# Transformer block with grouped attention, similarity-weighted convolution and routed low-rank FFN

A Trainium2 kernel in raw Bass, and a series of changes to it. Each change is traced through the code, then its result is given.

The kernel handles 32 images in two parts, each a software pipeline in which the five engines run their own instruction streams. `steps` unrolls the first and last steps and puts the middle ones in a two-step `Fori`, so `at_step` sites exist only where the step number is a Python integer. Part1 makes the projections, the attention and the cosine similarities, and starts the output projection. Part2 finishes the output projection and runs the convolution, the low-rank FFN and the normalisations. Many matmul operands are split into a high and a low F32R half, results pass through DRAM scratch and shared SBUF buffers, and counted semaphores order the engines and the DMAs inside each part.

## The inputs

The reference program's inputs, by name, type and shape:

~~~text
x: float32 [32, 128, 1024]
ctx_4096: float32 [32, 128, 1024]
L0_attn_wq: float32 [1024, 1024]
L0_attn_wk: float32 [256, 1024]
L0_attn_wv: float32 [256, 1024]
L0_attn_wo: float32 [1024, 1024]
L0_xattn_weight: float32 [128, 128, 3]
L0_ffn_A: float32 [8, 16, 1024]
L0_ffn_B: float32 [8, 1024, 16]
L0_ffn_Wr: float32 [8, 1024]
L0_ffn_br: float32 [8]
~~~

## The kernel

This version passes the check below. Parts that the changes do not touch are left out, as marked.

~~~python
from contextlib import ExitStack
import numpy as np
import concourse.bass as bass
from concourse import mybir
F32 = mybir.dt.float32
F32R = mybir.dt.float32r
ALU = mybir.AluOpType
ACT = mybir.ActivationFunctionType
AX = mybir.AxisListType
B, S, D = 32, 128, 1024
P = 128
KT = D // P
HEADS, KVH, DH = 32, 8, 32
NU = 2
NI = KVH // NU
NJ = HEADS // KVH
NC = NU * NJ
HALF = DH // 2
BANK = 512
KV = KVH * DH
NG = 3
SLOTS = NG * KT
R, H = 16, 8
HR = H * R
LOWW = HR + H
FFN_SCALE = float(H) * 2.0
LN_EPS = 1e-5
COS_EPS = 1e-8
MASKED = 1e30
TAPS = 3
CB = D // P
SIM_PAD = 16
SIM_TABLE = (0, 0, 1, 2, 2)
SB = 32
QB = S // SB
RUNS = [(-(-S * m // TAPS), S * (m + 1) // TAPS) for m in range(TAPS)]
EDGES = [RUNS[m][1] for m in range(TAPS - 1)]
assert [SIM_TABLE[2 * e + k] for e in range(2) for k in range(TAPS)] == \
    [(TAPS * c + k) // S for c in EDGES for k in range(TAPS)]
def after(t, per, k):
    return t * per + k
# ... lines 42 to 47 left out
def valid(t):
    return not isinstance(t, int) or 0 <= t < B
def at_step(t, n):
    return isinstance(t, int) and t == n
def steps(eng, step, first, last, lead, tail):
    lo, hi = first + lead, last - tail + 1
    assert lo % 2 == 0 and hi % 2 == 0
    for t in range(first, lo):
        step(t, t % 2)
    with eng.Fori(lo // 2, hi // 2) as i:
        step(i * 2, 0)
        step(i * 2 + 1, 1)
    for t in range(hi, last + 1):
        step(t, t % 2)
# ... lines 62 to 68 left out
def build(nc, xT, x, ctx_in, wqkv, wo, wx, wa, wb, br, rope, mask, ident, out):
    ot_dram = nc.dram_tensor("ot_scratch", [B, P, D], F32, kind="Internal").ap()
    cs_dram = nc.dram_tensor("cs_scratch", [B, 2, D], F32, kind="Internal").ap()
    sim_dram = nc.dram_tensor("sim_scratch", [B, len(SIM_TABLE), D + SIM_PAD], F32, kind="Internal").ap()
    with ExitStack() as both:
        weights = both.enter_context(nc.sbuf_tensor("weights", [P, 2 * NG * KT * BANK], F32R))
        raw = both.enter_context(nc.sbuf_tensor("raw", [P, 2, D], F32))
        halves = both.enter_context(nc.sbuf_tensor("halves", [P, 2, 2, KT, S], F32R))
        wo_ps = [both.enter_context(nc.psum_tensor(f"wo_ps{n}", [P, BANK], F32)) for n in range(2)]
        xn0 = both.enter_context(nc.sbuf_tensor("xn0", [P, D], F32))
        kept = both.enter_context(nc.sbuf_tensor("kept", [P, D // 4 + BANK], F32))
        att = both.enter_context(nc.sbuf_tensor("att", [P, TAPS, D], F32))
        handoff = (
            xn0, [both.enter_context(nc.semaphore(f"xn_in{n}")) for n in range(2)],
            [both.enter_context(nc.semaphore(f"o_in{n}")) for n in range(2)],
            both.enter_context(nc.semaphore("o_hi")),
            both.enter_context(nc.semaphore("o_lo")),
            both.enter_context(nc.semaphore("wo_done")),
            [both.enter_context(nc.semaphore(f"ot_out{n}")) for n in range(NU)],
            both.enter_context(nc.semaphore("ot_read")),
            both.enter_context(nc.semaphore("sim_made")),
            both.enter_context(nc.semaphore("sim_out")),
            both.enter_context(nc.semaphore("added0")),
            both.enter_context(nc.semaphore("counted0")),
            both.enter_context(nc.sbuf_tensor("y0", [P, D], F32)),
            both.enter_context(nc.sbuf_tensor("stats0", [P, 2, 6], F32)),
            both.enter_context(nc.sbuf_tensor("xn1", [P, D], F32)),
            (kept[:, 0:D // 4], kept[:, D // 4:]),
            att, [both.enter_context(nc.semaphore(f"att_in{n}")) for n in range(2)],
            both.enter_context(nc.semaphore("own_out")),
            both.enter_context(nc.sbuf_tensor("mv0", [P, 2], F32)),
            both.enter_context(nc.sbuf_tensor("moments", [P, 4, 3], F32)),
            both.enter_context(nc.sbuf_tensor("power", [P, 1], F32)),
            [both.enter_context(nc.semaphore(n)) for n in ("averaged0", "var_done0", "rstd_done0", "shifted0")])
# ... lines 103 to 107 left out
def part1(nc, ctx, weights, raw, halves, wo_ps, handoff, xT, ctx_in, wqkv, wo, wx, wb,
          rope, mask, ident, x, ot_dram, cs_dram, sim_dram):
    def sb(name, shape, dt=F32):
        return ctx.enter_context(nc.sbuf_tensor(name, shape, dt))
    def ps(name):
        return ctx.enter_context(nc.psum_tensor(name, [P, BANK], F32))
    def sem(name):
        return ctx.enter_context(nc.semaphore(name))
# ... lines 116 to 176 left out
    nb_done = sem("nb_done")
    summed = sem("summed")
    cs_out = sem("cs_out")
    held = sem("held")
    later_in = [sem(f"later_in{n}") for n in range(3)]
    later_hi = sem("later_hi")
    later_lo = [sem("later_lo_dve"), sem("later_lo_pool")]
    cs_in = sem("cs_in")
    cs_bound = sem("cs_bound")
    root = sem("root")
    cos_step = sem("cos_step")
    LAST = B + 1
    LEAD, TAIL = 4, 14
    FIRST = B // 2
    EARLY = B - 12
    PERIOD = SLOTS // NC
    AHEAD = 4
    BEHIND = 2
    MOVES = 16 * QB * (QB + 1) // 2
    STAGES = 8
    WARM = 3
    WK = 2
    GP = KT // WK
    PIECES = NG * GP
    HD = D // 2
    block = ctx.enter_context(nc.Block())
    def stage(n):
        u, i = divmod(n % 4, NI // WK)
        home = (blocks, pt)[n % STAGES // 4]
        return home[:, u, i * 2:(i + 1) * 2].rearrange("p k j i q -> p k (j i q)")
    def w_piece(n, part):
        return w_sb[:, part, n // GP, (n % GP) * WK:(n % GP + 1) * WK, :]
    wo_sb, wb_sb, wx_sb = later_weights(weights)
    LATER = KT + 2
    BY_POOL = (1, 3, 5, 8, 9)
# ... lines 212 to 224 left out
    QD = D // 4
    HALF_QD = QD // 2
# ... lines 227 to 237 left out
    def _(sp):
# ... lines 239 to 241 left out
        def load_ctx(t):
# ... lines 243 to 245 left out
            sp.dma_start(ctx_t[:], bass.AP(tensor=first.tensor, offset=first.offset,
                                           ap=[[CB * S, P], [1, (CB + 1) * S]])).then_inc(c_in, 16)
        def move_v(t, par):
            wait(sp, pv_done, after(t - 2, NU, NU))
            wait(sp, rope_read, after(t, NG, 1))
            sp.dma_start(v_t[:, par], v_new[:, par]).then_inc(v_in, 16)
        def move_p(a, u):
            if at_step(a, 0):
                sp.wait_ge(set_up, 3)
            wait(sp, turned, after(a, NC, NJ * (u + 1)))
            if u == 1:
# ... lines 257 to 271 left out
        def load_later(n):
# ... lines 273 to 277 left out
            elif n == 2:
                wait(sp, o_lo, 2)
            else:
                later_done(sp, max(m for m in range(n) if lands(m) == lands(n)))
            dst, arrived = landing[lands(n)], later_in[lands(n)]
            if n < KT:
                sp.dma_start(dst, wo[:, n, :]).then_inc(arrived, 16)
            elif n == KT + 1:
                sp.dma_start(dst, wb).then_inc(arrived, 16)
            else:
                sp.dma_start(dst[:, 0:TAPS * P], wx).then_inc(arrived, 16)
        def load_o(t):
            wait(sp, x_lo, 2 * (B - 1 + t))
# ... lines 291 to 295 left out
        def load_third_o():
            later_done(sp, KT)
            for u in range(NU):
                wait(sp, ot_out[u], after(2, 16, 16))
            sp.dma_start(raw[:, 0], ot_dram[2]).then_inc(o_in[0], 16)
        def load_sums(late):
            first, count = (FIRST, B - FIRST) if late else (0, FIRST)
            sq_sums, nb_sums = sim_parts(late)[0:2]
            sums = cs_dram[first, 0, 0:1]
            sp.wait_ge(cs_out, 16 * (B if late else EARLY))
            sp.wait_ge(summed, B if late else EARLY)
            for dst, at, width in ((sq_sums, 0, QD + 1), (nb_sums, D, QD)):
                sp.dma_start(dst, bass.AP(tensor=sums.tensor, offset=sums.offset + at,
                                          ap=[[2 * D, count], [QD, 4], [1, width]])).then_inc(cs_in, 16)
        def store_zeros():
            sp.wait_ge(set_up, 1)
            for row in range(2):
                sp.dma_start(sim_dram[:, row, 0:1], zero[0:B, :],
                             allow_slow_non_contiguous=True).then_inc(sim_out, 16)
        def store_sims(late):
            first, count = (FIRST, B - FIRST) if late else (0, FIRST)
            to_right, to_own = sim_parts(late)[3:5]
            sp.wait_ge(sim_made, 2 * late + 1)
            for n, shift in ((0, 1), (1, 1), (3, 0), (4, 0)):
                sp.dma_start(sim_row(sim_dram, n, shift, first, count), to_right).then_inc(sim_out, 16)
            sp.wait_ge(sim_made, 2 * late + 2)
            sp.dma_start(sim_row(sim_dram, 2, 0, first, count), to_own).then_inc(own_out, 16)
        sp.dma_start(xraw[:, 0], xT[0]).then_inc(x_in[0], 16)
        for n in range(PIECES):
# ... lines 325 to 334 left out
        def step(t, par):
# ... lines 336 to 379 left out
                load_later(3)
            if valid(a):
                move_p(a, 0)
            if at_step(t, B):
                load_later(9)
                load_third_o()
            if at_step(t, B - 2):
                load_later(0)
            if valid(b) and not at_step(t, LAST):
                store_first_half(b)
            if at_step(t, B):
                store_later_half(b)
            for n in range(len(RUNS) + 1):
                if at_step(t, EARLY + 6 + n):
                    if n == 0:
                        sp.wait_ge(own_out, 16)
                        sp.wait_ge(sim_out, 16 * 6)
                    start_att(sp, att, att_in[0], sim_dram, 0, 0, D, (n,))
            if at_step(t, B - 1):
                load_later(4)
                sp.dma_start(xn1[:], x[1]).then_inc(xn_in[1], 16)
        steps(sp, step, 0, LAST, LEAD, TAIL)
        sp.wait_ge(ot_out[1], 16 * (B - 1))
    @block.tensor
    def _(pe):
        def project(t, par, g, k):
            if g == 0 and k == 0:
                wait(pe, x_lo, after(t, 2, 2))
            if k == 0:
                wait(pe, rope_read, after(t, NG, g - 1))
            if isinstance(t, int) and t == 0 and k % WK == 0:
                pe.wait_ge(w_lo, g * GP + k // WK + 1)
# ... lines 412 to 414 left out
            if k == KT - 1:
                mm.then_inc(qkv_done, 1)
        def turn_k(t, par):
            wait(pe, roped, after(t, NG, 1))
            wait(pe, qt_in, after(t - 1, NU, NU))
            for u in range(NU):
                mm = pe.transpose(turn_ps[:, u * P:(u + 1) * P], kx[par][:, u * P:(u + 1) * P], id_t[:])
            mm.then_inc(k_turned, 1)
        def turn_q(t, u):
            wait(pe, roped, after(t, NG, 2 + u))
            if u == 1:
                wait(pe, qt_in, after(t, NU, 1))
# ... lines 427 to 454 left out
        def project_out(t, n, k):
            if n == 0 and k == 0:
                wait(pe, o_lo, 2 * (t + 1))
            if t == 0 and n == 0:
                later_done(pe, k)
            if t == 0 and k == 0:
                wait(pe, rope_read, after(B - 1, NG, n + 2))
            if t == 1 and k == 0:
                wait(pe, added0, n + 1)
# ... lines 464 to 466 left out
            if k == KT - 1:
                mm.then_inc(wo_done, 1)
        def step(t, par):
            a, b, c = t - 1, t - 2, t - 3
            if at_step(t, 0):
                pe.wait_ge(set_up, 2)
                for _ in range(WARM):
                    pe.matmul(s_ps[0][:], sm[:, 0, 0:P], sm[:, 0], start=True, stop=True)
                for s in range(SLOTS):
                    if s == 2 * KT + 3:
                        pe.wait_ge(consts_in, 48)
                        turn_k(0, 0)
                    project(0, 0, s // KT, s % KT)
                turn_q(0, 0)
                for k in range(AHEAD):
                    project(1, 1, 0, k)
                return
            for s in range(SLOTS):
                if valid(a):
                    if s % (NJ * PERIOD) == 1:
                        score(a, 1 - par, s // (NJ * PERIOD))
                    if s == 9:
                        turn_q(a, 1)
                if s == 1 and valid(c) and not at_step(t, LAST):
                    weigh(c, 1 - par, 1)
                if s == 1 + NJ * PERIOD and valid(b):
                    weigh(b, par, 0)
                if s == 17 and at_step(t, LAST):
                    for k in range(KT):
                        project_out(1, 0, k)
                if s == 17 and (at_step(t, B) or at_step(t, LAST)):
                    weigh(b, par, 1)
                if valid(t):
                    if s == 17:
                        turn_k(t, par)
                    if s == 22:
                        turn_q(t, 0)
                    if not (at_step(t, 1) and s < AHEAD):
                        project(t, par, s // KT, s % KT)
                if at_step(t, B) and s % PERIOD > 0:
                    project_out(0, s % PERIOD - 1, s // PERIOD)
        steps(pe, step, 0, LAST, LEAD, TAIL)
    @block.vector
    def _(dve):
        def rotate(t, par, g):
# ... lines 512 to 514 left out
            heads = width // DH
            wait(dve, qkv_done, after(t, NG, g + 1))
            wait(dve, roped, after(t, NG, g - 1))
            q3 = src[:, 0:width].rearrange("p (h d) -> p h d", d=DH)
            o1 = rot1[:, r, 0:width].rearrange("p (h d) -> p h d", d=DH)
# ... lines 520 to 560 left out
        def neighbours_of_second():
            dve.wait_ge(c_in, 16 * 2)
            dve.wait_ge(summed, 1)
            dve.tensor_tensor(nb[:], ctx_t[:, 0:D], ctx_t[:, S:S + D], ALU.mult).then_inc(nb_done, 2)
        def add_first(half):
            cols = slice(half * BANK, (half + 1) * BANK)
            dve.wait_ge(wo_done, half + 1)
            dve.wait_ge(xn_in[0], 16)
            dve.wait_ge(roped, NG * B)
            dve.tensor_tensor(y0[:, cols], wo_ps[half][:], xn0[:, cols], ALU.add).then_inc(added0, 1)
            dve.wait_ge(added0, half + 1)
            dve.bn_stats(stats0[:, half], y0[:, cols]).then_inc(counted0, 1)
        def low_third_out():
            dve.wait_ge(o_hi, 3)
            hi, lo = (halves[:, 0, part].rearrange("p t s -> p (t s)") for part in range(2))
            dve.tensor_tensor(lo, raw[:, 0], hi.bitcast(F32), ALU.subtract).then_inc(o_lo, 2)
        def average_first():
            averaged0, var_done0 = first_steps[0:2]
            dve.wait_ge(counted0, 2)
            dve.bn_aggr(mv0[:], stats0[:]).then_inc(averaged0, 1)
            dve.wait_ge(averaged0, 1)
            dve.tensor_scalar(moments[:, 2, 0:1], mv0[:, 0:1], -1.0, None, ALU.mult)
            dve.tensor_scalar(moments[:, 0, 0:1], mv0[:, 1:2], LN_EPS, None, ALU.add).then_inc(var_done0, 1)
        def bound_sums(late):
            sums, _, norm = sim_parts(late)[0:3]
            dve.wait_ge(cs_in, 32 * (late + 1))
            dve.tensor_scalar(norm, sums, COS_EPS * COS_EPS, None, ALU.max).then_inc(cs_bound, 1)
        def invert_norms(late, lo, hi):
            norm = sim_parts(late)[2][:, lo:hi]
            dve.wait_ge(root, late + 1)
            dve.reciprocal(norm, norm).then_inc(cos_step, 1)
        def pair_norms(late):
            norm, to_right, to_own = sim_parts(late)[2:5]
            dve.wait_ge(cos_step, 4 * late + 2)
            dve.tensor_tensor(to_right, norm[:, 0:QD], norm[:, 1:QD + 1], ALU.mult).then_inc(cos_step, 1)
            dve.tensor_tensor(to_own, norm[:, 0:QD], norm[:, 0:QD], ALU.mult).then_inc(cos_step, 1)
        def cosines(late):
            sums, mults, _, to_right, to_own = sim_parts(late)
            dve.wait_ge(cos_step, 4 * late + 3)
            dve.tensor_tensor(to_right, to_right, mults, ALU.mult).then_inc(sim_made, 1)
            dve.wait_ge(cos_step, 4 * late + 4)
            dve.tensor_tensor(to_own, to_own, sums[:, 0:QD], ALU.mult).then_inc(sim_made, 1)
        for n in range(PIECES):
            dve.wait_ge(w_hi, n + 1)
            dve.tensor_tensor(w_piece(n, 1), stage(n), w_piece(n, 0).bitcast(F32), ALU.subtract).then_inc(w_lo, 1)
            if n == 2 * GP - 1:
                dve.wait_ge(consts_in, 48)
# ... lines 608 to 610 left out
        def step(t, par):
            a, b = t - 1, t - 2
            if at_step(t, 0):
                dve.wait_ge(x_hi, 2)
                dve.tensor_tensor(xs[:, 1, 1], xraw[:, 1], xs[:, 1, 0].bitcast(F32), ALU.subtract).then_inc(x_lo, 2)
                return
            for p in range(NC):
# ... lines 618 to 652 left out
                    bound_sums(True)
                if at_step(t, B) and p in (2, 4, 5):
                    low_later(p + 2)
                if at_step(t, B) and p == 7:
                    add_first(0)
            if at_step(t, LAST):
                add_first(1)
                average_first()
                invert_norms(True, 0, HALF_QD)
                invert_norms(True, HALF_QD, QD + 1)
                pair_norms(True)
                cosines(True)
                low_third_out()
        steps(dve, step, 0, LAST, LEAD, TAIL)
    @block.scalar
    def _(act):
        def high_x(t, par):
            wait(act, x_in[par], arrivals(t, par))
            wait(act, qkv_done, after(t - 2, NG, NG))
            nc.scalar.copy(xs[:, par, 0], xraw[:, par]).then_inc(x_hi, 1)
        def square(t):
            wait(act, c_in, after(t, 16, 16))
            wait(act, cs_out, after(t, 16, 0))
            for j in range(CB):
                cols = slice(j * S, (j + 1) * S)
                ins = nc.scalar.activation(sq[:, cols], ctx_t[:, cols], ACT.Square, accum_out=csum[:, 0, j:j + 1])
            ins.then_inc(sq_done, 1)
        def copy_q(t, u):
            wait(act, q_turned, after(t, NU, u + 1))
            wait(act, scored, after(t - 1, NU, u + 1))
            nc.scalar.copy(qt[:, u], turn_ps[:]).then_inc(qt_in, 1)
        def copy_k(t, par):
            wait(act, k_turned, after(t, 1, 1))
            wait(act, scored, after(t - 2, NU, NU))
            nc.scalar.copy(kt[:, par], turn_ps[:, 0:KV]).then_inc(kt_in, 1)
        def exponent(a, c):
            wait(act, masked, after(a, NC, c + 1))
# ... lines 690 to 696 left out
        def read_ot(a, u):
            wait(act, pv_done, after(a, NU, u + 1))
            if at_step(a, B - 1):
                if u == 0:
                    act.wait_ge(added0, 2)
                nc.scalar.copy((ot_first, ot_last)[u], pv_ps[:]).then_inc(ot_read, 1)
                return
            wait(act, ot_out[u], after(a, 16, 0))
            nc.scalar.copy(ot[:, u], pv_ps[:]).then_inc(ot_read, 1)
        def move_last_row():
            qb = QB - 1
# ... lines 708 to 712 left out
        def high_later(n):
            act.wait_ge(qkv_done, after(B - 1, NG, min(n // (KT // 2), 2) + 1))
            parts = later_parts(n)
            arrived = [m for m in range(n + 1) if lands(m) == lands(n)]
            act.wait_ge(later_in[lands(n)], 16 * sum(len(later_parts(m)) for m in arrived))
            for src, hi, _ in parts:
                ins = nc.scalar.copy(hi, src)
            ins.then_inc(later_hi, 1)
        high_x(0, 0)
        for n in range(PIECES):
            act.wait_ge(w_in[n % STAGES], 16 * (n // STAGES + 1))
            nc.scalar.copy(w_piece(n, 0), stage(n)).then_inc(w_hi, 1)
        def load_fourth_o():
            act.wait_ge(o_lo, 4)
            for u in range(NU):
                act.wait_ge(ot_out[u], 16 * 4)
            act.dma_start(raw[:, 1], ot_dram[3]).then_inc(o_in[1], 16)
        def take_root(late):
            norm = sim_parts(late)[2]
            act.wait_ge(cs_bound, late + 1)
            nc.scalar.activation(norm, norm, ACT.Sqrt).then_inc(root, 1)
        def high_out(t):
            act.wait_ge(o_in[t % 2], 16 * (t // 2 + 1))
            if t < 2:
                act.wait_ge(qkv_done, after(B - 2 + t, NG, NG))
            else:
                act.wait_ge(wo_done, 2 * (t - 1))
            nc.scalar.copy(halves[:, t % 2, 0].rearrange("p t s -> p (t s)"), raw[:, t % 2]).then_inc(o_hi, 1)
        def step(t, par):
            a, b, c = t - 1, t - 2, t - 3
            if at_step(t, 0):
                copy_k(0, 0)
                high_x(1, 1)
                square(0)
                copy_q(0, 0)
                return
            if valid(t) and not at_step(t, 1):
                square(t)
            for p in range(NC):
                if p == 7 and at_step(t, LAST):
                    move_last_row()
                if p == 3 and valid(a):
                    copy_q(a, 1)
                if p == 2 and valid(t + 1):
                    high_x(t + 1, 1 - par)
                if p == 3 and valid(c) and not at_step(t, LAST):
                    read_ot(c, 1)
                if p == 5 and valid(b) and not at_step(t, LAST):
                    read_ot(b, 0)
                if p == 7 and at_step(t, LAST):
                    read_ot(b, 0)
                    high_later(9)
                    load_fourth_o()
                    high_out(2)
                if p == 5 and at_step(t, EARLY):
                    take_root(False)
                if p == 7 and (at_step(t, B) or at_step(t, LAST)):
                    read_ot(b, 1)
                if p == 6 and valid(t):
                    copy_k(t, par)
                if p == 7 and valid(t):
                    copy_q(t, 0)
                if valid(a):
                    exponent(a, p)
                if at_step(t, 1) and p == 3:
                    square(1)
# ... lines 779 to 796 left out
    def _(pool):
        def low_x(t, par, half):
            k = slice(half * KT // 2, (half + 1) * KT // 2)
            wait(pool, x_hi, after(t, 1, 1))
            pool.tensor_tensor(xs[:, par, 1, k], xraw[:, par, k], xs[:, par, 0, k].bitcast(F32),
                               ALU.subtract).then_inc(x_lo, 1)
        def neighbour(t, half):
            lo, hi = half * HD, (half + 1) * HD
            wait(pool, c_in, after(t, 16, 16))
            wait(pool, summed, after(t - 1, 1, 1))
            pool.tensor_tensor(nb[:, lo:hi], ctx_t[:, lo:hi], ctx_t[:, lo + S:hi + S], ALU.mult).then_inc(nb_done, 1)
        def add_k(t, par):
            r = par % 2
            wait(pool, rope_read, after(t, NG, 1))
            wait(pool, k_turned, after(t - 1, 1, 1))
            pool.tensor_tensor(kx[par], rot1[:, r, 0:KV], rot2[:, r, 0:KV], ALU.add).then_inc(roped, 1)
        def add_q(t, par, u):
            r = (par + 1 + u) % 2
            wait(pool, rope_read, after(t, NG, 2 + u))
            wait(pool, q_turned, after(t - 1, NU, u + 1))
            pool.tensor_tensor(qn[u][:], rot1[:, r], rot2[:, r], ALU.add).then_inc(roped, 1)
        def scale(a, c):
            wait(pool, inverted, after(a, NC, c + 1))
            wait(pool, turned, after(a, NC, c - 1))
            pool.tensor_tensor(pn[:, c % 2].rearrange("p (i s) -> p i s", i=NI),
                               pexp[:, c % 2].rearrange("p (i s) -> p i s", i=NI),
                               prec[:, c % 2].unsqueeze(2).broadcast_to([P, NI, S]), ALU.mult).then_inc(scaled, 1)
        def invert_root_first():
            _, var_done0, rstd_done0, shifted0 = first_steps
# ... lines 826 to 828 left out
            pool.tensor_tensor(moments[:, 3, 0:1], moments[:, 2, 0:1], moments[:, 1, 0:1], ALU.mult).then_inc(shifted0, 1)
        pool.memset(zero[:], 0.0).then_inc(set_up, 1)
        pool.memset(sm[:, 0], 0.0).then_inc(set_up, 1)
        pool.memset(power[:], -0.5)
        low_x(0, 0, 0)
# ... lines 834 to 839 left out
        def low_out(t, half):
            cols = slice(half * HD, (half + 1) * HD)
            pool.wait_ge(o_hi, t + 1)
            hi, lo = (halves[:, t, part].rearrange("p t s -> p (t s)")[:, cols] for part in range(2))
            pool.tensor_tensor(lo, raw[:, t, cols], hi.bitcast(F32), ALU.subtract).then_inc(o_lo, 1)
        def step(t, par):
            a, b = t - 1, t - 2
            if at_step(t, 0):
                add_k(0, 0)
                pool.wait_ge(w_lo, PIECES - STAGES + STAGES // 2)
                pool.memset(pt[:], 0.0).then_inc(set_up, 1)
                add_q(0, 0, 0)
                neighbour(0, 0)
                neighbour(0, 1)
                return
            for p in range(NC):
                if p == 3 and valid(t):
                    add_k(t, par)
                if p == 5 and valid(t):
                    add_q(t, par, 0)
                if p == 0 and valid(a):
                    add_q(a, 1 - par, 1)
                if p == 0 and valid(b):
                    scale(b, NC - 1)
                if p > 0 and valid(a):
                    scale(a, p - 1)
                if p in (2, 3) and valid(t + 1):
                    low_x(t + 1, 1 - par, p - 2)
                if at_step(t, 1) and p in (6, 7):
                    neighbour(2, p - 6)
                if p in (5, 7) and valid(t + 1) and not at_step(t, 1):
                    neighbour(t + 1, (p - 5) // 2)
                if at_step(t, B - 1):
                    if p in (3, 4):
                        low_out(0, p - 3)
                    if p in (6, 7):
                        low_later(1 + 2 * (p - 6))
                if at_step(t, B) and p in (3, 6):
                    low_later(p + 2)
                if at_step(t, B) and p == 7:
                    low_out(1, 0)
            if at_step(t, LAST):
                low_out(1, 1)
                invert_root_first()
                low_later(9)
        steps(pool, step, 0, LAST, LEAD, TAIL)
def start_att(sp, att, arrived, sim_dram, t, lo, hi, parts=range(len(RUNS) + 1)):
    cols, width = slice(lo, hi), hi - lo
    for n in parts:
        if n < len(RUNS):
            (first, last), row = RUNS[n], (0, 2, 3)[n]
            sp.dma_start(att[first:last, :, cols],
                         sim_dram[t, row, cols].unsqueeze(0).unsqueeze(0).broadcast_to([last - first, TAPS, width])
                         ).then_inc(arrived, 16)
        else:
            rows = sim_dram[t, 0:TAPS, cols]
            both_edges = bass.AP(tensor=rows.tensor, offset=rows.offset,
                                 ap=[[2 * (D + SIM_PAD), 2]] + [list(d) for d in rows.ap])
            sp.dma_start(att[EDGES[0]:EDGES[1] + 1:EDGES[1] - EDGES[0], :, cols], both_edges).then_inc(arrived, 16)
def sim_row(sim_dram, n, shift, first, count):
    row = sim_dram[first, n, 0:1]
    return bass.AP(tensor=row.tensor, offset=row.offset + shift,
                   ap=[[len(SIM_TABLE) * (D + SIM_PAD), count], [D // 4, 4], [1, D // 4]])
def part2(nc, ctx, weights, raw, halves, wo_ps, handoff, x, wa, br, ident, ot_dram, sim_dram, out):
    def sb(name, shape, dt=F32):
        return ctx.enter_context(nc.sbuf_tensor(name, shape, dt))
    def ps(name):
        return ctx.enter_context(nc.psum_tensor(name, [P, BANK], F32))
    def sem(name):
        return ctx.enter_context(nc.semaphore(name))
    wo_sb, wb_sb, wx_sb = later_weights(weights)
    wx_sb = wx_sb.rearrange("p l (k o) -> p l k o", k=TAPS)
    PB = 3
# ... lines 913 to 976 left out
    LAST = B + 2
    LEAD, TAIL = 6, 5
    UNITS = 2 * TAPS
    SLOTS2 = 2 * KT
    CONV_AT = (13, 13, 13, 20, 20, 20)
    FIRST_CONV_AT = (15, 16, 17, 18, 19, 20)
    LOWCHAIN = 2
    WARM = 8
# ... lines 985 to 992 left out
    def third_y(t):
        return yz[1] if at_step(t, B - 1) else y3
# ... lines 995 to 1022 left out
        def step(t, par):
            if at_step(t, 0):
                sp.wait_ge(ot_read, NU * B)
                sp.dma_start(ot_dram[B - 1, :, BANK:D], ot_last).then_inc(ot_out[1], 16)
            if at_step(t, 4):
                sp.wait_ge(ot_out[1], 16 * B)
                sp.wait_ge(sim_out, 16 * 10)
            if at_step(t, 1):
                sp.wait_ge(own_out, 16 * 2)
                sp.wait_ge(ot_out[0], 16 * B)
            if valid(t + 2) and not at_step(t, 0) and not at_step(t, 1):
                load_o(t + 2, par)
            if valid(t + 1) and not at_step(t, 0):
                load_xn(t + 1, 1 - par)
            if valid(t) and not at_step(t, 0):
                load_att(t, 0)
            if at_step(t, 1):
                sp.dma_start(id_t[:], ident).then_inc(consts_in, 16)
                sp.dma_start(br_t[:], br).then_inc(consts_in, 16)
                sp.dma_start(wa_t[:], wa).then_inc(consts_in, 16)
            if valid(t - 3):
                wait(sp, normed[2], after(t - 3, 1, 1))
                if at_step(t - 3, B - 1):
                    sp.dma_start(out[t - 3, :, 0:BANK], res[:, 1 - par, 0:BANK]).then_inc(stored[1 - par], 16)
                    sp.wait_ge(late_normed, 1)
                    sp.dma_start(out[t - 3, :, BANK:D], res[:, 1 - par, BANK:D]).then_inc(last_stored, 16)
                else:
                    sp.dma_start(out[t - 3], res[:, 1 - par]).then_inc(stored[1 - par], 16)
            if valid(t) and not at_step(t, 0):
                load_att(t, 1)
# ... lines 1053 to 1121 left out
        def step(t, par):
            o, c, f, z = t, t - 1, t - 2, t - 3
            for s in range(SLOTS2):
                if valid(z):
                    if s == 1:
                        turn_low(z)
                    if s == 4:
                        expand(z)
                for m in range(UNITS):
                    if valid(f) and conv_at(f)[m] == s + SLOTS2:
                        convolve(f, m)
                    if valid(c) and conv_at(c)[m] == s:
                        convolve(c, m)
                if valid(f):
                    if s == 12:
                        turn_x2(f, par, 0)
                        turn_x2(f, par, 1)
                    if s == 14:
                        reduce_rank(f)
                if valid(o) and not at_step(o, 0) and not (at_step(o, 1) and s < KT):
                    project(o, par, s // KT, s % KT)
# ... lines 1143 to 1159 left out
        carry_x2(B - 2, 0, 1)
        turn_low(B - 2)
        turn_x2(B - 1, 1, 0)
        turn_x2(B - 1, 1, 1)
        reduce_rank(B - 1)
        expand(B - 2)
        turn_low(B - 1)
        expand(B - 1)
    @block.vector
    def _(dve):
        dve.memset(x1[:, :, 0:1], 0.0).then_inc(set_up, 1)
        dve.memset(x1[:, :, D + 1:D + 2], 0.0).then_inc(set_up, 1)
        dve.wait_ge(set_up, 2)
        def add(t, par, n, half):
            cols = slice(half * BANK, (half + 1) * BANK)
            if n == 0:
                wait(dve, wo_done, after(t, 2, half + 1))
                if half == 0:
                    wait(dve, xn_in[par], arrivals(t, par))
                dst = yz[0][:, cols]
                ins = dve.tensor_tensor(dst, wo_ps[half][:], xn[par][:, cols], ALU.add)
            elif n == 1:
                wait(dve, conv_done, after(t, UNITS, TAPS * (half + 1)))
                wait(dve, normed[1], after(t - 1, 1, 1))
                dst = yz[1][:, cols]
                ins = dve.tensor_tensor(dst, conv_ps[half][:], x1[:, par, 1 + half * BANK:1 + (half + 1) * BANK], ALU.add)
            else:
                wait(dve, ffn_done, after(t, 2, half + 1))
                if at_step(t, B - 1):
                    dve.wait_ge(normed[1], B)
                else:
                    wait(dve, normed[2], after(t - 1, 1, 1))
                dst = third_y(t)[:, cols]
                ins = dve.scalar_tensor_tensor(dst, ffn_place(t)[half][:], FFN_SCALE, x2[:, par, cols], ALU.mult, ALU.add)
            ins.then_inc(added[n], 1)
# ... lines 1195 to 1217 left out
        def multiply(t, par, m):
            h, k = divmod(m, TAPS)
            if m == 0:
                wait(dve, att_in[0], after(t, 64, 64))
            elif k == 0:
                wait(dve, att_in[1], after(t, 64, 0))
            if own_home(t, m):
                wait(dve, o_lo, 2 * ((m - PB) // 2 + B - 1))
            else:
                wait(dve, prod_lo, after(t, UNITS, m - PB + 1))
# ... lines 1228 to 1233 left out
        def rest_last(m):
            dve.wait_ge(prod_hi, after(B - 1, UNITS, m + 1))
            dve.tensor_tensor(prods_home(B - 1, m, 1), prod_home(B - 1, m), prods_home(B - 1, m, 0).bitcast(F32),
                              ALU.subtract).then_inc(last_lo, 1)
        def make_part():
            dve.wait_ge(consts_in, 48)
# ... lines 1240 to 1269 left out
        def step(t, par):
            c, f, z = t - 1, t - 2, t - 3
            if valid(c):
                if not at_step(c, 0):
                    add(c, 1 - par, 0, 1)
                    count(c, 0, 1)
            if valid(z):
                low_lt(z)
            if valid(c) and not at_step(c, 0):
                average(c, 0)
            if valid(z):
                add(z, 1 - par, 2, 0)
                add(z, 1 - par, 2, 1)
            if valid(c):
                multiply(c, 1 - par, 0)
            if valid(f):
                add(f, par, 1, 1)
                count(f, 1, 1)
                average(f, 1)
            if valid(c):
                multiply(c, 1 - par, 1)
            if valid(z):
                count(z, 2, 0)
                count(z, 2, 1)
                average(z, 2)
            if valid(c):
                multiply(c, 1 - par, 2)
            if valid(t) and not at_step(t, 0):
                add(t, par, 0, 0)
                count(t, 0, 0)
            if valid(c):
                multiply(c, 1 - par, 3)
                multiply(c, 1 - par, 4)
                add(c, 1 - par, 1, 0)
                count(c, 1, 0)
            if valid(f):
                route(f)
            if valid(c):
                multiply(c, 1 - par, 5)
            if valid(f):
                gate_low(f)
# ... lines 1311 to 1350 left out
    def _(act):
        def high_o(t, par):
            wait(act, o_in[par], arrivals(t, par))
            wait(act, wo_done, after(t - 2, 2, 2))
            nc.scalar.copy(os_t[:, par, 0].rearrange("p t s -> p (t s)"), oraw[:, par]).then_inc(o_hi, 1)
        def high_prod(t, m):
            wait(act, prod_done, after(t, UNITS, m + 1))
            if own_home(t, m):
                wait(act, wo_done, 2 * ((m - PB) // 2 + B - 1))
            else:
                wait(act, conv_done, after(t, UNITS, m - PB + 1))
            nc.scalar.copy(prods_home(t, m, 0), prod_home(t, m)).then_inc(prod_hi, 1)
        def halves_of(t):
            return ((0, BANK), (BANK, D)) if at_step(t, B - 1) else ((0, D),)
        def normalise1(t, par):
            wait(act, shifted[0], after(t, 1, 1))
            for lo, hi in halves_of(t):
                ins = nc.scalar.activation(x1[:, par, 1 + lo:1 + hi], yz[0][:, lo:hi], ACT.Identity, bias=shift[0][:],
                                           scale=rstd[0][:])
                if hi < D:
                    ins.then_inc(first_normed, 1)
            ins.then_inc(normed[0], 1)
# ... lines 1373 to 1389 left out
        def high_lt(t):
            wait(act, low_turned, after(t, 1, 1))
            if at_step(t, B - 1):
                wait(act, wo_done, 2 * B)
            else:
                wait(act, ffn_done, after(t - 1, 2, 2))
            nc.scalar.copy(lt_home(t, 0), ffn_place(t)[1][:, 0:S]).then_inc(lt_hi, 1)
        def scale_out(t, half):
            cols = slice(half * BANK, (half + 1) * BANK)
# ... lines 1399 to 1405 left out
                cols = slice(half * BANK, (half + 1) * BANK if third(t) < 2 else D)
                src = ffn_out(t)[half][:] if at_step(t, B - 2) else third_y(t)[:, cols]
                ins = nc.scalar.activation(res[:, par, cols], src, ACT.Identity, bias=shift[third(t)][:],
                                           scale=rstd[third(t)][:])
            ins.then_inc(normed[2], 1)
        def step(t, par):
            c, f, z = t - 1, t - 2, t - 3
            early = not at_step(t, 0) and not at_step(t, 1)
            if valid(t + 1) and early:
                high_o(t + 1, 1 - par)
            if valid(z):
                high_lt(z)
            if valid(c):
                normalise1(c, 1 - par)
                high_prod(c, 0)
                high_prod(c, 1)
            if valid(f):
                normalise2(f, par)
            if valid(c):
                high_prod(c, 2)
            if valid(z):
                normalise3(z, 1 - par)
            if valid(f):
                copy_x2(f, 0)
            if valid(c):
                high_prod(c, 3)
            if valid(f):
                copy_x2(f, 1)
            if valid(c):
                high_prod(c, 4)
            if valid(f):
                gates(f)
            if valid(c):
                high_prod(c, 5)
# ... lines 1440 to 1463 left out
    def _(pool):
        def low_o(t, par, half):
            cols = slice(half * D // 2, (half + 1) * D // 2)
            wait(pool, o_hi, after(t, 1, 1))
            hi, lo = (os_t[:, par, part].rearrange("p t s -> p (t s)")[:, cols] for part in range(2))
            pool.tensor_tensor(lo, oraw[:, par, cols], hi.bitcast(F32), ALU.subtract).then_inc(o_lo, 1)
        def invert_root(t, n):
            own = third(t) if n == 2 else n
            wait(pool, var_done[n], after(t, 1, 1))
            if own == n:
                wait(pool, normed[n], after(t - 1, 1, 1))
            pool.tensor_tensor(rstd[own][:], var[own][:], power[:], ALU.pow).then_inc(rstd_done[n], 1)
            pool.wait_ge(rstd_done[n], after(t, 1, 1))
            pool.tensor_tensor(shift[own][:], nmean[own][:], rstd[own][:], ALU.mult).then_inc(shifted[n], 1)
        def low_prod(t, m):
            wait(pool, prod_hi, after(t, UNITS, m + 1))
            pool.tensor_tensor(prods[:, m % PB, 1], prod[:, m % PB], prods[:, m % PB, 0].bitcast(F32),
                               ALU.subtract).then_inc(prod_lo, 1)
        def add_out(t, par, half):
            cols = slice(half * BANK, (half + 1) * BANK)
            pool.wait_ge(scaled_out, 2 * (t - B + 3) + half + 1)
            pool.tensor_tensor(third_y(t)[:, cols], third_y(t)[:, cols], x2[:, par, cols], ALU.add).then_inc(summed_out, 1)
        def step(t, par):
            c, f, z = t - 1, t - 2, t - 3
            early = not at_step(t, 0) and not at_step(t, 1)
            if valid(c) and not at_step(c, 0):
                invert_root(c, 0)
            if valid(t + 1) and early:
                low_o(t + 1, 1 - par, 0)
            if valid(c):
                low_prod(c, 0)
            if valid(f):
                invert_root(f, 1)
            if valid(c):
                low_prod(c, 1)
            if valid(z):
                invert_root(z, 2)
            if valid(c):
                low_prod(c, 2)
            if valid(t + 1) and early:
                low_o(t + 1, 1 - par, 1)
            if valid(c):
                for m in range(3, UNITS):
                    low_prod(c, m)
# ... lines 1508 to 1524 left out
def kernel(**inputs):
# ... lines 1526 to 1549 left out
    args = [nc.dram_tensor(k, v.shape, mybir.dt.from_np(v.dtype), kind="ExternalInput").ap()
            for k, v in arrays.items()]
    out = nc.dram_tensor("out", (B, S, D), F32, kind="ExternalOutput").ap()
# ... lines 1553 to 1556 left out
~~~

## The check

Each version is built for the chip and then run in the instruction-level simulator with its race detector on. The run must end, and the outputs must be finite and agree with the reference within bounds. A version can fail by a data race (a PSUM bank conflict among them), a semaphore race, a deadlock, NaN or inf, wrong values, a read of memory that it has not written, or a refusal by the build. The simulator fills memory that was never written with NaN and refuses most reads of bytes that still belong to an earlier tile.

## Change 1, to the kernel above

~~~diff
--- before.py
+++ after.py
@@ -389,12 +389,10 @@
                 store_first_half(b)
             if at_step(t, B):
                 store_later_half(b)
-            for n in range(len(RUNS) + 1):
-                if at_step(t, EARLY + 6 + n):
-                    if n == 0:
-                        sp.wait_ge(own_out, 16)
-                        sp.wait_ge(sim_out, 16 * 6)
-                    start_att(sp, att, att_in[0], sim_dram, 0, 0, D, (n,))
+            if at_step(t, EARLY + 6):
+                sp.wait_ge(own_out, 16)
+                sp.wait_ge(sim_out, 16 * 6)
+                start_att(sp, att, att_in[0], sim_dram, 0, 0, D)
             if at_step(t, B - 1):
                 load_later(4)
                 sp.dma_start(xn1[:], x[1]).then_inc(xn_in[1], 16)
~~~

The four DMAs that fill att for the first image, formerly issued one per step from EARLY + 6 on, are all issued at step EARLY + 6. Two things are to be checked: whether the waits on own_out and sim_out cover every sim_dram row that start_att reads, and whether att_in[0] reaches 64 only when all of att has landed.

For image 0, `start_att` reads rows 0, 2 and 3 of `sim_dram`, and its edge piece reads rows 0 to 2 and 2 to 4, columns 0 to 1023. `store_zeros` writes column 0 of rows 0 and 1 with two DMAs. `store_sims(False)` writes rows 0, 1, 3 and 4 with four, so `sim_out` is 16 * 6 once all six have landed. Row 2 goes out on `own_out`, worth 16. The late stores wait for `sim_made` at 3, which takes `cosines(True)` at `LAST`. Both waits stand before the single `start_att` call at step 26, so all five rows are covered.

The default `parts` gives four DMAs. They fill partitions 0 to 41, 43 to 84, 86 to 127, and then 42 and 85: all 128, none twice. Each adds 16 to `att_in[0]`, and `multiply` waits for 64 for image 0. The Trainium skill's page "DMA: Bandwidth & Descriptors" states that only the full 16 of a DMA means its data has landed. A sum of 64 needs the full 16 of all four, whatever their order.

Verdict: it passes the check.

Result: the version passed the check.

## Change 2, on top of change 1

~~~diff
--- before.py
+++ after.py
@@ -186,9 +186,9 @@
     root = sem("root")
     cos_step = sem("cos_step")
     LAST = B + 1
-    LEAD, TAIL = 4, 14
-    FIRST = B // 2
-    EARLY = B - 12
+    LEAD, TAIL = 4, 10
+    FIRST = 3 * B // 4
+    EARLY = B - 8
     PERIOD = SLOTS // NC
     AHEAD = 4
     BEHIND = 2
@@ -568,10 +568,6 @@
             dve.tensor_tensor(y0[:, cols], wo_ps[half][:], xn0[:, cols], ALU.add).then_inc(added0, 1)
             dve.wait_ge(added0, half + 1)
             dve.bn_stats(stats0[:, half], y0[:, cols]).then_inc(counted0, 1)
-        def low_third_out():
-            dve.wait_ge(o_hi, 3)
-            hi, lo = (halves[:, 0, part].rearrange("p t s -> p (t s)") for part in range(2))
-            dve.tensor_tensor(lo, raw[:, 0], hi.bitcast(F32), ALU.subtract).then_inc(o_lo, 2)
         def average_first():
             averaged0, var_done0 = first_steps[0:2]
             dve.wait_ge(counted0, 2)
@@ -660,7 +656,6 @@
                 invert_norms(True, HALF_QD, QD + 1)
                 pair_norms(True)
                 cosines(True)
-                low_third_out()
         steps(dve, step, 0, LAST, LEAD, TAIL)
     @block.scalar
     def _(act):
@@ -730,12 +725,9 @@
             act.wait_ge(cs_bound, late + 1)
             nc.scalar.activation(norm, norm, ACT.Sqrt).then_inc(root, 1)
         def high_out(t):
-            act.wait_ge(o_in[t % 2], 16 * (t // 2 + 1))
-            if t < 2:
-                act.wait_ge(qkv_done, after(B - 2 + t, NG, NG))
-            else:
-                act.wait_ge(wo_done, 2 * (t - 1))
-            nc.scalar.copy(halves[:, t % 2, 0].rearrange("p t s -> p (t s)"), raw[:, t % 2]).then_inc(o_hi, 1)
+            act.wait_ge(o_in[t], 16)
+            act.wait_ge(qkv_done, after(B - 2 + t, NG, NG))
+            nc.scalar.copy(halves[:, t, 0].rearrange("p t s -> p (t s)"), raw[:, t]).then_inc(o_hi, 1)
         def step(t, par):
             a, b, c = t - 1, t - 2, t - 3
             if at_step(t, 0):
@@ -761,7 +753,6 @@
                     read_ot(b, 0)
                     high_later(9)
                     load_fourth_o()
-                    high_out(2)
                 if p == 5 and at_step(t, EARLY):
                     take_root(False)
                 if p == 7 and (at_step(t, B) or at_step(t, LAST)):
@@ -881,19 +872,15 @@
                 invert_root_first()
                 low_later(9)
         steps(pool, step, 0, LAST, LEAD, TAIL)
-def start_att(sp, att, arrived, sim_dram, t, lo, hi, parts=range(len(RUNS) + 1)):
+def start_att(sp, att, arrived, sim_dram, t, lo, hi):
     cols, width = slice(lo, hi), hi - lo
-    for n in parts:
-        if n < len(RUNS):
-            (first, last), row = RUNS[n], (0, 2, 3)[n]
-            sp.dma_start(att[first:last, :, cols],
-                         sim_dram[t, row, cols].unsqueeze(0).unsqueeze(0).broadcast_to([last - first, TAPS, width])
-                         ).then_inc(arrived, 16)
-        else:
-            rows = sim_dram[t, 0:TAPS, cols]
-            both_edges = bass.AP(tensor=rows.tensor, offset=rows.offset,
-                                 ap=[[2 * (D + SIM_PAD), 2]] + [list(d) for d in rows.ap])
-            sp.dma_start(att[EDGES[0]:EDGES[1] + 1:EDGES[1] - EDGES[0], :, cols], both_edges).then_inc(arrived, 16)
+    for (first, last), row in zip(RUNS, (0, 2, 3)):
+        sp.dma_start(att[first:last, :, cols],
+                     sim_dram[t, row, cols].unsqueeze(0).unsqueeze(0).broadcast_to([last - first, TAPS, width])
+                     ).then_inc(arrived, 16)
+    rows = sim_dram[t, 0:TAPS, cols]
+    both_edges = bass.AP(tensor=rows.tensor, offset=rows.offset, ap=[[2 * (D + SIM_PAD), 2]] + [list(d) for d in rows.ap])
+    sp.dma_start(att[EDGES[0]:EDGES[1] + 1:EDGES[1] - EDGES[0], :, cols], both_edges).then_inc(arrived, 16)
 def sim_row(sim_dram, n, shift, first, count):
     row = sim_dram[first, n, 0:1]
     return bass.AP(tensor=row.tensor, offset=row.offset + shift,
@@ -1167,7 +1154,6 @@
     def _(dve):
         dve.memset(x1[:, :, 0:1], 0.0).then_inc(set_up, 1)
         dve.memset(x1[:, :, D + 1:D + 2], 0.0).then_inc(set_up, 1)
-        dve.wait_ge(set_up, 2)
         def add(t, par, n, half):
             cols = slice(half * BANK, (half + 1) * BANK)
             if n == 0:
@@ -1413,6 +1399,8 @@
                 high_o(t + 1, 1 - par)
             if valid(z):
                 high_lt(z)
+            if at_step(t, 1):
+                high_o(2, 0)
             if valid(c):
                 normalise1(c, 1 - par)
                 high_prod(c, 0)
@@ -1481,11 +1469,15 @@
             cols = slice(half * BANK, (half + 1) * BANK)
             pool.wait_ge(scaled_out, 2 * (t - B + 3) + half + 1)
             pool.tensor_tensor(third_y(t)[:, cols], third_y(t)[:, cols], x2[:, par, cols], ALU.add).then_inc(summed_out, 1)
+        pool.wait_ge(set_up, 2)
         def step(t, par):
             c, f, z = t - 1, t - 2, t - 3
             early = not at_step(t, 0) and not at_step(t, 1)
             if valid(c) and not at_step(c, 0):
                 invert_root(c, 0)
+            if at_step(t, 1):
+                low_o(2, 0, 0)
+                low_o(2, 0, 1)
             if valid(t + 1) and early:
                 low_o(t + 1, 1 - par, 0)
             if valid(c):
~~~

TAIL becomes 10, FIRST and EARLY become 24, the third O is split by part2's high_o and low_o, and the set_up wait moves from the Vector to the Pool engine. Two things are to be checked: whether o_hi and o_lo reach the counts their waiters expect for the third O, and whether multiply reads the edge columns of x1 only after both memsets have completed.

`high_out(0)` and `high_out(1)` bring `o_hi` to 2, and `high_o(2, 0)` makes it 3, the count that `low_o(2, 0, half)` waits for. The four `low_out` calls give `o_lo` 4, which `load_fourth_o` asks for, and the two `low_o` halves make 6. The counts hold.

The Vector engine memsets columns 0 and 1025 of `x1`. Its step 1 skips `add` and `average` for image 0, so `multiply(c, 1 - par, 0)` comes next, and its first tap takes in column 0. The wait on `set_up` stands on Pool. `normalise1` of image 0 waits for `shifted[0]`, which `invert_root_first` raises before Pool reaches that wait. Behind it Pool raises `o_lo`, at 6 against the at least 62 of `multiply`'s `own_home` branch, and `prod_lo`, which follows a finished product.

Only program order joins memset and read. The Trainium skill's page "VectorE: DVE Perf Modes" calls that unsafe without a semaphore, though one intervening op sufficed in its measurements. The second memset is one, so the detector's rule is what breaks: a data race on `x1`.

Verdict: it fails with a data race.

Result: the version failed with a data race.

~~~text
RaceCondition: Single-core race (core 0)
READ(x1) without proper synchronization with prior op WRITE(x1) which is DVE instruction #2857, but this READ is only synchronized with DVE instructions through #2856.
Prior Instruction I-8219 : DVE Memset out=[dt.float32@x1_set:[[2052, 128], [1026, 2]]] mode=Const constant=0  update:S[set_up2]++1
Current Instruction I-8223 : DVE TensorTensor wait:S[normed0]>=1 out=[dt.float32@prod_set:[[1536, 128], [1, 512]]] in=[dt.float32@att_set:[[3072, 128], [1, 512]], dt.float32@x1_set:[[2052, 128], [1, 512]]] op=AluOpType.mult  update:S[prod_done]++1
~~~

## Change 3, on top of change 1

~~~diff
--- before.py
+++ after.py
@@ -186,9 +186,9 @@
     root = sem("root")
     cos_step = sem("cos_step")
     LAST = B + 1
-    LEAD, TAIL = 4, 14
-    FIRST = B // 2
-    EARLY = B - 12
+    LEAD, TAIL = 4, 10
+    FIRST = 3 * B // 4
+    EARLY = B - 8
     PERIOD = SLOTS // NC
     AHEAD = 4
     BEHIND = 2
@@ -568,10 +568,6 @@
             dve.tensor_tensor(y0[:, cols], wo_ps[half][:], xn0[:, cols], ALU.add).then_inc(added0, 1)
             dve.wait_ge(added0, half + 1)
             dve.bn_stats(stats0[:, half], y0[:, cols]).then_inc(counted0, 1)
-        def low_third_out():
-            dve.wait_ge(o_hi, 3)
-            hi, lo = (halves[:, 0, part].rearrange("p t s -> p (t s)") for part in range(2))
-            dve.tensor_tensor(lo, raw[:, 0], hi.bitcast(F32), ALU.subtract).then_inc(o_lo, 2)
         def average_first():
             averaged0, var_done0 = first_steps[0:2]
             dve.wait_ge(counted0, 2)
@@ -660,7 +656,6 @@
                 invert_norms(True, HALF_QD, QD + 1)
                 pair_norms(True)
                 cosines(True)
-                low_third_out()
         steps(dve, step, 0, LAST, LEAD, TAIL)
     @block.scalar
     def _(act):
@@ -730,12 +725,9 @@
             act.wait_ge(cs_bound, late + 1)
             nc.scalar.activation(norm, norm, ACT.Sqrt).then_inc(root, 1)
         def high_out(t):
-            act.wait_ge(o_in[t % 2], 16 * (t // 2 + 1))
-            if t < 2:
-                act.wait_ge(qkv_done, after(B - 2 + t, NG, NG))
-            else:
-                act.wait_ge(wo_done, 2 * (t - 1))
-            nc.scalar.copy(halves[:, t % 2, 0].rearrange("p t s -> p (t s)"), raw[:, t % 2]).then_inc(o_hi, 1)
+            act.wait_ge(o_in[t], 16)
+            act.wait_ge(qkv_done, after(B - 2 + t, NG, NG))
+            nc.scalar.copy(halves[:, t, 0].rearrange("p t s -> p (t s)"), raw[:, t]).then_inc(o_hi, 1)
         def step(t, par):
             a, b, c = t - 1, t - 2, t - 3
             if at_step(t, 0):
@@ -761,7 +753,6 @@
                     read_ot(b, 0)
                     high_later(9)
                     load_fourth_o()
-                    high_out(2)
                 if p == 5 and at_step(t, EARLY):
                     take_root(False)
                 if p == 7 and (at_step(t, B) or at_step(t, LAST)):
@@ -881,19 +872,15 @@
                 invert_root_first()
                 low_later(9)
         steps(pool, step, 0, LAST, LEAD, TAIL)
-def start_att(sp, att, arrived, sim_dram, t, lo, hi, parts=range(len(RUNS) + 1)):
+def start_att(sp, att, arrived, sim_dram, t, lo, hi):
     cols, width = slice(lo, hi), hi - lo
-    for n in parts:
-        if n < len(RUNS):
-            (first, last), row = RUNS[n], (0, 2, 3)[n]
-            sp.dma_start(att[first:last, :, cols],
-                         sim_dram[t, row, cols].unsqueeze(0).unsqueeze(0).broadcast_to([last - first, TAPS, width])
-                         ).then_inc(arrived, 16)
-        else:
-            rows = sim_dram[t, 0:TAPS, cols]
-            both_edges = bass.AP(tensor=rows.tensor, offset=rows.offset,
-                                 ap=[[2 * (D + SIM_PAD), 2]] + [list(d) for d in rows.ap])
-            sp.dma_start(att[EDGES[0]:EDGES[1] + 1:EDGES[1] - EDGES[0], :, cols], both_edges).then_inc(arrived, 16)
+    for (first, last), row in zip(RUNS, (0, 2, 3)):
+        sp.dma_start(att[first:last, :, cols],
+                     sim_dram[t, row, cols].unsqueeze(0).unsqueeze(0).broadcast_to([last - first, TAPS, width])
+                     ).then_inc(arrived, 16)
+    rows = sim_dram[t, 0:TAPS, cols]
+    both_edges = bass.AP(tensor=rows.tensor, offset=rows.offset, ap=[[2 * (D + SIM_PAD), 2]] + [list(d) for d in rows.ap])
+    sp.dma_start(att[EDGES[0]:EDGES[1] + 1:EDGES[1] - EDGES[0], :, cols], both_edges).then_inc(arrived, 16)
 def sim_row(sim_dram, n, shift, first, count):
     row = sim_dram[first, n, 0:1]
     return bass.AP(tensor=row.tensor, offset=row.offset + shift,
@@ -1413,6 +1400,8 @@
                 high_o(t + 1, 1 - par)
             if valid(z):
                 high_lt(z)
+            if at_step(t, 1):
+                high_o(2, 0)
             if valid(c):
                 normalise1(c, 1 - par)
                 high_prod(c, 0)
@@ -1481,11 +1470,15 @@
             cols = slice(half * BANK, (half + 1) * BANK)
             pool.wait_ge(scaled_out, 2 * (t - B + 3) + half + 1)
             pool.tensor_tensor(third_y(t)[:, cols], third_y(t)[:, cols], x2[:, par, cols], ALU.add).then_inc(summed_out, 1)
+        pool.wait_ge(set_up, 2)
         def step(t, par):
             c, f, z = t - 1, t - 2, t - 3
             early = not at_step(t, 0) and not at_step(t, 1)
             if valid(c) and not at_step(c, 0):
                 invert_root(c, 0)
+            if at_step(t, 1):
+                low_o(2, 0, 0)
+                low_o(2, 0, 1)
             if valid(t + 1) and early:
                 low_o(t + 1, 1 - par, 0)
             if valid(c):
~~~

TAIL becomes 10, FIRST and EARLY become 24, the third O is split by part2's high_o and low_o, and Pool gains a wait on set_up beside the Vector engine's. Two things are to be checked: whether high_o(2, 0) overwrites halves only after project_out(0, ...) has read it, and whether every at_step site falls in an unrolled step.

`project_out(0, n, k)` runs at step `B` in the slots with `s % PERIOD > 0`, with n 0 or 1 and k from 0 to 7. The last matmul of each n adds 1 to `wo_done`, so image 0 gives 2, and matmuls complete in program order. `high_o(2, 0)` waits for `after(t - 2, 2, 2)`, which is 2 for t = 2, so its copy into `halves` starts after both column halves of image 0 have been read. `low_o(2, 0, half)` waits for `o_hi` at 3, the count which that copy completes after `high_out(0)` and `high_out(1)`, so the low half is overwritten later still.

In part1, `hi` is 33 - 10 + 1 = 24, so the `Fori` covers steps 4 to 23 and steps 24 to 33 are unrolled. The printed sites are 0, 1, `EARLY` = 24, 30, 31, 32 and 33. Part2 has `LEAD` 6, so 0 to 5 are unrolled, as are the steps from 30 on (to 34 on the sync engine, to 31 on the others), and step 1 holds the new calls once each: `early` is false there. The Vector engine keeps its own wait for both `x1` memsets.

Verdict: it passes the check.

Result: the version passed the check.

## Change 4, on top of change 3

~~~diff
--- before.py
+++ after.py
@@ -568,6 +568,10 @@
             dve.tensor_tensor(y0[:, cols], wo_ps[half][:], xn0[:, cols], ALU.add).then_inc(added0, 1)
             dve.wait_ge(added0, half + 1)
             dve.bn_stats(stats0[:, half], y0[:, cols]).then_inc(counted0, 1)
+        def low_third_out():
+            dve.wait_ge(o_hi, 3)
+            hi, lo = (halves[:, 0, part].rearrange("p t s -> p (t s)") for part in range(2))
+            dve.tensor_tensor(lo, raw[:, 0], hi.bitcast(F32), ALU.subtract).then_inc(o_lo, 2)
         def average_first():
             averaged0, var_done0 = first_steps[0:2]
             dve.wait_ge(counted0, 2)
@@ -656,6 +660,7 @@
                 invert_norms(True, HALF_QD, QD + 1)
                 pair_norms(True)
                 cosines(True)
+                low_third_out()
         steps(dve, step, 0, LAST, LEAD, TAIL)
     @block.scalar
     def _(act):
@@ -725,9 +730,12 @@
             act.wait_ge(cs_bound, late + 1)
             nc.scalar.activation(norm, norm, ACT.Sqrt).then_inc(root, 1)
         def high_out(t):
-            act.wait_ge(o_in[t], 16)
-            act.wait_ge(qkv_done, after(B - 2 + t, NG, NG))
-            nc.scalar.copy(halves[:, t, 0].rearrange("p t s -> p (t s)"), raw[:, t]).then_inc(o_hi, 1)
+            act.wait_ge(o_in[t % 2], 16 * (t // 2 + 1))
+            if t < 2:
+                act.wait_ge(qkv_done, after(B - 2 + t, NG, NG))
+            else:
+                act.wait_ge(wo_done, 2 * (t - 1))
+            nc.scalar.copy(halves[:, t % 2, 0].rearrange("p t s -> p (t s)"), raw[:, t % 2]).then_inc(o_hi, 1)
         def step(t, par):
             a, b, c = t - 1, t - 2, t - 3
             if at_step(t, 0):
@@ -753,6 +761,7 @@
                     read_ot(b, 0)
                     high_later(9)
                     load_fourth_o()
+                    high_out(2)
                 if p == 5 and at_step(t, EARLY):
                     take_root(False)
                 if p == 7 and (at_step(t, B) or at_step(t, LAST)):
@@ -1400,8 +1409,6 @@
                 high_o(t + 1, 1 - par)
             if valid(z):
                 high_lt(z)
-            if at_step(t, 1):
-                high_o(2, 0)
             if valid(c):
                 normalise1(c, 1 - par)
                 high_prod(c, 0)
@@ -1470,15 +1477,11 @@
             cols = slice(half * BANK, (half + 1) * BANK)
             pool.wait_ge(scaled_out, 2 * (t - B + 3) + half + 1)
             pool.tensor_tensor(third_y(t)[:, cols], third_y(t)[:, cols], x2[:, par, cols], ALU.add).then_inc(summed_out, 1)
-        pool.wait_ge(set_up, 2)
         def step(t, par):
             c, f, z = t - 1, t - 2, t - 3
             early = not at_step(t, 0) and not at_step(t, 1)
             if valid(c) and not at_step(c, 0):
                 invert_root(c, 0)
-            if at_step(t, 1):
-                low_o(2, 0, 0)
-                low_o(2, 0, 1)
             if valid(t + 1) and early:
                 low_o(t + 1, 1 - par, 0)
             if valid(c):
~~~

The split of the third O returns to part1's high_out and low_third_out, and part2 loses high_o(2, 0), its two low_o calls and Pool's set_up wait. Two things are to be checked: whether o_lo reaches 4 in load_fourth_o only after raw[:, 1] has been read, and whether multiply's reads of x1's edge columns are ordered after the memsets.

The four `low_out` calls on Pool each add 1 to `o_lo`, and `low_third_out` adds 2. `low_third_out` waits for `o_hi` at 3, whose third increment comes from `high_out(2)`. On ACT that call stands after `load_fourth_o`, so it runs only once `o_lo` has reached 4. The 4 can therefore come only from `low_out`. Both halves of `low_out(1, half)` read `raw[:, 1, cols]` after `o_hi` reaches 2, so `high_out(1)` has read it too. Every read of `raw[:, 1]` is finished when the fourth O is loaded over it.

The two memsets write columns 0 and 1025 of `x1`, and each adds 1 to part2's `set_up` on completion. `dve.wait_ge(set_up, 2)` stands directly after them in the Vector engine's own stream, and every `multiply` comes later in that stream. The wait passes only when both have completed, so the reads of the edge columns are ordered. Pool's removed wait stood before `low_o`, `low_prod` and `invert_root`, which read other buffers than `x1`.

Verdict: it passes the check.

Result: the version passed the check.

## Change 5, on top of change 3

~~~diff
--- before.py
+++ after.py
@@ -725,9 +725,12 @@
             act.wait_ge(cs_bound, late + 1)
             nc.scalar.activation(norm, norm, ACT.Sqrt).then_inc(root, 1)
         def high_out(t):
-            act.wait_ge(o_in[t], 16)
-            act.wait_ge(qkv_done, after(B - 2 + t, NG, NG))
-            nc.scalar.copy(halves[:, t, 0].rearrange("p t s -> p (t s)"), raw[:, t]).then_inc(o_hi, 1)
+            act.wait_ge(o_in[t % 2], 16 * (t // 2 + 1))
+            if t < 2:
+                act.wait_ge(qkv_done, after(B - 2 + t, NG, NG))
+            else:
+                act.wait_ge(wo_done, 2 * (t - 1))
+            nc.scalar.copy(halves[:, t % 2, 0].rearrange("p t s -> p (t s)"), raw[:, t % 2]).then_inc(o_hi, 1)
         def step(t, par):
             a, b, c = t - 1, t - 2, t - 3
             if at_step(t, 0):
@@ -753,6 +756,7 @@
                     read_ot(b, 0)
                     high_later(9)
                     load_fourth_o()
+                    high_out(2)
                 if p == 5 and at_step(t, EARLY):
                     take_root(False)
                 if p == 7 and (at_step(t, B) or at_step(t, LAST)):
@@ -1154,7 +1158,6 @@
     def _(dve):
         dve.memset(x1[:, :, 0:1], 0.0).then_inc(set_up, 1)
         dve.memset(x1[:, :, D + 1:D + 2], 0.0).then_inc(set_up, 1)
-        dve.wait_ge(set_up, 2)
         def add(t, par, n, half):
             cols = slice(half * BANK, (half + 1) * BANK)
             if n == 0:
~~~

Part1 again calls high_out(2), part2 keeps high_o(2, 0) and low_o for the third O, and the Vector engine's wait on set_up is removed. Two things are to be checked: whether low_o reads the high half of the third O in halves with no write to it outstanding, and whether multiply reads x1's edge columns only after both memsets have completed.

`high_out(0)`, `high_out(1)` and now `high_out(2)` raise `o_hi` to 3 in part1. In part2's step 1, `high_o(2, 0)` copies the third O into the same high half of `halves` again, and its completion is the fourth increment. `low_o(2, 0, 0)` reads that high half on Pool after waiting for `after(2, 1, 1)`, which is 3. `high_out(2)` alone satisfies it, so the read and the second write by ACT have no order between them. This is a data race on `halves`. Both copies carry the same bytes, but the count stays one ahead: `low_o` for image 3 waits for 4, which `high_o(2, 0)` supplies before `high_o(3, 1)` has written its half, so a chip can be harmed too.

The Vector engine's wait on `set_up` is also gone, so `multiply` of image 0 reads `x1`'s column 0 with only program order behind its memset. That fault is met second. `multiply` reads what `normalise1` of image 0 writes, and ACT's in-order queue runs `normalise1` after `high_o(2, 0)`, while `low_o`, behind Pool's earlier work, needs only `o_hi` at 3 and Pool's `set_up` wait.

Verdict: it fails with a data race.

Result: the version failed with a data race.

~~~text
RaceCondition: Single-core race (core 0)
READ(halves) without proper synchronization with prior op WRITE(halves) which is Activation instruction #1505, but this READ is only synchronized with Activation instructions through #1504.
Prior Instruction I-9024 : ACT TensorCopy wait:S[wo_done]>=2 out=[dt.float32r@halves_set:[[4096, 128], [1, 1024]]] in=[dt.float32@raw_set:[[2048, 128], [1, 1024]]]  update:S[o_hi]++1
Current Instruction I-9510 :  PL TensorTensor wait:S[o_hi]>=3 out=[dt.float32r@halves_set+1024:[[4096, 128], [1, 512]]] in=[dt.float32@raw_set:[[2048, 128], [1, 512]], dt.float32@halves_set:[[4096, 128], [1, 512]]] op=AluOpType.subtract  update:S[o_lo]++1
~~~

## Change 6, on top of change 3

~~~diff
--- before.py
+++ after.py
@@ -725,9 +725,12 @@
             act.wait_ge(cs_bound, late + 1)
             nc.scalar.activation(norm, norm, ACT.Sqrt).then_inc(root, 1)
         def high_out(t):
-            act.wait_ge(o_in[t], 16)
-            act.wait_ge(qkv_done, after(B - 2 + t, NG, NG))
-            nc.scalar.copy(halves[:, t, 0].rearrange("p t s -> p (t s)"), raw[:, t]).then_inc(o_hi, 1)
+            act.wait_ge(o_in[t % 2], 16 * (t // 2 + 1))
+            if t < 2:
+                act.wait_ge(qkv_done, after(B - 2 + t, NG, NG))
+            else:
+                act.wait_ge(wo_done, 2 * (t - 1))
+            nc.scalar.copy(halves[:, t % 2, 0].rearrange("p t s -> p (t s)"), raw[:, t % 2]).then_inc(o_hi, 1)
         def step(t, par):
             a, b, c = t - 1, t - 2, t - 3
             if at_step(t, 0):
@@ -753,6 +756,7 @@
                     read_ot(b, 0)
                     high_later(9)
                     load_fourth_o()
+                    high_out(2)
                 if p == 5 and at_step(t, EARLY):
                     take_root(False)
                 if p == 7 and (at_step(t, B) or at_step(t, LAST)):
@@ -1154,7 +1158,6 @@
     def _(dve):
         dve.memset(x1[:, :, 0:1], 0.0).then_inc(set_up, 1)
         dve.memset(x1[:, :, D + 1:D + 2], 0.0).then_inc(set_up, 1)
-        dve.wait_ge(set_up, 2)
         def add(t, par, n, half):
             cols = slice(half * BANK, (half + 1) * BANK)
             if n == 0:
@@ -1400,8 +1403,6 @@
                 high_o(t + 1, 1 - par)
             if valid(z):
                 high_lt(z)
-            if at_step(t, 1):
-                high_o(2, 0)
             if valid(c):
                 normalise1(c, 1 - par)
                 high_prod(c, 0)
~~~

The third O's high half moves back to part1's high_out(2), its low half stays with low_o in part2, and the Vector engine's wait on set_up is removed. Two things are to be checked: whether the memsets of x1's edge columns complete before multiply reads them, and whether low_o(2, 0, ...) waits on an o_hi count that only a finished high_out(2) can give.

Two Vector memsets write columns 0 and 1025 of `x1` and raise `set_up` to 2, and the wait for that count is now on Pool alone. In step 1 the Vector engine skips `add` and `average` for image 0 and comes to `multiply(c, 1 - par, 0)`, the tap that starts at column 0. Its data comes from `normalise1`, which waits for `shifted[0]`. For image 0 that is raised by `invert_root_first` in part1, ahead of Pool's wait. Pool's later `prod_lo` follows the product itself. The memset and the read share a queue and no semaphore, which the Trainium skill's page "VectorE: DVE Perf Modes" says does not order a read after a write. The second memset stands between them, and that page measured one intervening op as enough, so it is the detector's rule that is broken.

`high_out(0)`, `high_out(1)` and `high_out(2)` raise `o_hi` once each when their copies complete. `low_o(2, 0, half)` waits for `after(2, 1, 1)` = 3, so it needs the finished third copy. That place holds, and the version falls to the race on `x1`.

Verdict: it fails with a data race.

Result: the version failed with a data race.

~~~text
RaceCondition: Single-core race (core 0)
READ(x1) without proper synchronization with prior op WRITE(x1) which is DVE instruction #2857, but this READ is only synchronized with DVE instructions through #2856.
Prior Instruction I-8222 : DVE Memset out=[dt.float32@x1_set:[[2052, 128], [1026, 2]]] mode=Const constant=0  update:S[set_up2]++1
Current Instruction I-8226 : DVE TensorTensor wait:S[normed0]>=1 out=[dt.float32@prod_set:[[1536, 128], [1, 512]]] in=[dt.float32@att_set:[[3072, 128], [1, 512]], dt.float32@x1_set:[[2052, 128], [1, 512]]] op=AluOpType.mult  update:S[prod_done]++1
~~~
